# Cross-attention with RMS-normalised heads, then a top-4 mixture-of-experts feed-forward block

A Trainium2 kernel in raw Bass, and a series of changes to it. Each change is traced through the code, then its result is given.

The kernel handles four batches of 256 tokens, with a separate instruction stream for each engine and explicit semaphores between them. For each batch, `step` runs 16 half-steps `h`. TensorE computes scores, value products and the next batch's projections, ScalarE does the exponentials and PSUM copies, VectorE normalises and splits operands into high and low float32r parts, and GpSimd rounds the high parts and computes reciprocal square roots. A router then picks four of eight experts per token, and three matrix layers per expert add into `acc` under `gates`. Counted semaphores such as `qkv_ready`, `normed`, `parts_ready`, `c_full` and `c_free` order the engines, and `Links` makes an engine wait for its own earlier instructions.

## The inputs

The reference program's inputs, by name, type and shape:

~~~text
x: float32 [4, 256, 256]
ctx_2048: float32 [4, 256, 256]
L0_xattn_Wq: float32 [256, 256]
L0_xattn_Wk: float32 [256, 256]
L0_xattn_Wv: float32 [256, 256]
L0_ffn_router_w: float32 [256, 8]
L0_ffn_w1: float32 [8, 256, 512]
L0_ffn_w2: float32 [8, 512, 512]
L0_ffn_w3: float32 [8, 512, 256]
~~~

## The kernel

This version passes the check below.

~~~python
from contextlib import ExitStack
import concourse.bass as bass
import concourse.mybir as mybir
F32 = mybir.dt.float32
F32R = mybir.dt.float32r
I32 = mybir.dt.int32
ALU = mybir.AluOpType
ACT = mybir.ActivationFunctionType
AX = mybir.AxisListType.X
B, N, D = 4, 256, 256
P = 128
H, HD = 32, 8
TPB = N // P
T = B * TPB
KD = D // P
HQ = 4
Q = H // HQ
STRIP = 32
E, I, TOP = 8, 512, 4
KI = I // P
HALF = B * N // 2
HT = HALF // P
LN_EPS, RMS_EPS = 1e-5, 1e-6
SCALE = float(HD) ** -0.5
MAGIC = float(0x5F3759DF)
NEWTON = 3
PREP_AT = (0, 1, 2, 4, 5)
QK_AT = (0, 2, 3, 5, 6, 7, 8)
O_AT = (0, 1, 3, 4)
WARM = 12
W1C, W2C, W3C = KD * I, KI * I, KI * D
SPLIT = 512
C_USES = 5
NORMS0 = 4
XC0 = 5
V_PARTS = 2 * TPB
class Links:
    def __init__(self, eng, sem):
        self.eng, self.sem, self.n = eng, sem, 0
    def mark(self, ins):
        ins.then_inc(self.sem, 1)
        self.n += 1
        return self.n
    def wait(self, value):
        self.eng.wait_ge(self.sem, value)
    def after(self, ins):
        self.wait(self.mark(ins))
def build(nc, x, ctx, Wq, Wk, Wv, rw, w1, w2, w3, out):
    es = ExitStack()
    def sb(name, cols, dt=F32):
        return es.enter_context(nc.sbuf_tensor(name, [P, *cols], dt))
    def sem(name):
        return es.enter_context(nc.semaphore(name))
    with es:
        ident = sb("ident", [P])
        x_sb = sb("x_sb", [T, D])
        ctx_sb = sb("ctx_sb", [TPB, D])
        w_raw = sb("w_raw", [3, TPB, D])
        wT_hi, wT_lo = sb("wT_hi", [3, KD, D], F32R), sb("wT_lo", [3, KD, D], F32R)
        rw_sb = sb("rw_sb", [KD, P])
        rw_hi, rw_lo = sb("rw_hi", [KD, P], F32R), sb("rw_lo", [KD, P], F32R)
        before = sb("before", [E, E])
        stats1, mv1 = sb("stats1", [T, 6]), sb("mv1", [T, 2])
        a1, y1, t1 = sb("a1", [T]), sb("y1", [T]), sb("t1", [T])
        stats2, mv2 = sb("stats2", [TPB, 6]), sb("mv2", [TPB, 2])
        a2, y2, t2 = sb("a2", [TPB]), sb("y2", [TPB]), sb("t2", [TPB])
        ssq = sb("ssq", [2, TPB * H])
        a3, y3, t3 = sb("a3", [2, TPB * H]), sb("y3", [2, TPB * H]), sb("t3", [2, TPB * H])
        xn = sb("xn", [TPB, D])
        xT_hi, xT_lo = sb("xT_hi", [KD, N], F32R), sb("xT_lo", [KD, N], F32R)
        cT_hi, cT_lo = sb("cT_hi", [KD, N], F32R), sb("cT_lo", [KD, N], F32R)
        q_sb = sb("q_sb", [TPB, D])
        kv_sb = sb("kv_sb", [TPB, 2 * D])
        tmp = sb("tmp", [2, TPB * D])
        big = [sb(f"big{i}", [4, I], F32R) for i in range(4)]
        qk_part = [big[i][:].rearrange("p a b -> p (a b)") for i in range(2)]
        qkT = [big[2 + i] for i in range(2)]
        v_ext = sb("v_ext", [TPB, H, STRIP])
        probs = sb("probs", [2, HQ, TPB * N])
        oT = sb("oT", [Q, N])
        r_den = sb("r_den", [4, H // 2])
        att = sb("att", [TPB, D])
        x2n = sb("x2n", [TPB, D])
        acc = sb("acc", [T, D])
        x2T_hi, x2T_lo = sb("x2T_hi", [KD, T * P], F32R), sb("x2T_lo", [KD, T * P], F32R)
        logT = sb("logT", [T * P])
        logits = sb("logits", [T, E])
        row = sb("row", [4, T])
        pr = sb("pr", [T, E])
        silu_scratch = sb("silu_scratch", [1])
        gt = sb("gt", [T * E, E])
        eq = sb("eq", [T * E, E])
        gates = sb("gates", [T, E])
        raw = sb("raw", [W1C + W2C + W3C])
        w_hi, w_lo = sb("w_hi", [W1C + W2C + W3C], F32R), sb("w_lo", [W1C + W2C + W3C], F32R)
        silu = probs[:, 0]
        h1_hi, h1_lo, h2_hi, h2_lo = big[0], big[1], big[2], big[3]
        s_bank = [es.enter_context(nc.psum_tensor(f"s_bank{i}", [P, 512], F32)) for i in range(4)]
        pv_bank = es.enter_context(nc.psum_tensor("pv_bank", [P, 512], F32))
        bank_a = es.enter_context(nc.psum_tensor("bank_a", [P, 512], F32))
        bank_b = es.enter_context(nc.psum_tensor("bank_b", [P, 512], F32))
        bank_c = es.enter_context(nc.psum_tensor("bank_c", [P, 512], F32))
        out_bank = [pv_bank, bank_a, bank_b, bank_c]
        x_in, x_rest_in, ctx_in, (wq_in, wk_in, wv_in), rw_in = sem("x_in"), sem("x_rest_in"), sem("ctx_in"), [sem("wq_in"), sem("wk_in"), sem("wv_in")], sem("rw_in")
        w_in = [sem("w1_in"), sem("w2_in"), sem("w3_in")]
        ident_ready, v_const_ready, mask_ready = sem("ident_ready"), sem("v_const_ready"), sem("mask_ready")
        pool_zeroed = sem("pool_zeroed")
        dve_step, pool_step, act_step = sem("dve_step"), sem("pool_step"), sem("act_step")
        a_full, pro_full, hi_copied, xc_ready, qkv_ready = sem("a_full"), sem("pro_full"), sem("hi_copied"), sem("xc_ready"), sem("qkv_ready")
        b_full, b_free = sem("b_full"), sem("b_free")
        c_full, c_free = sem("c_full"), sem("c_free")
        mv1_ready, rstd1_ready, xn_ready = sem("mv1_ready"), sem("rstd1_ready"), sem("xn_ready")
        parts_ready, v_ready = sem("parts_ready"), sem("v_ready")
        normed, hi_ready, k_hi_ready, q_hi_ready = sem("normed"), sem("hi_ready"), sem("k_hi_ready"), sem("q_hi_ready")
        s_full, exp_done, pv_done, pv_free = sem("s_full"), sem("exp_done"), sem("pv_done"), sem("pv_free")
        mv2_ready, rstd2_ready, x2n_ready, x2T_ready = sem("mv2_ready"), sem("rstd2_ready"), sem("x2n_ready"), sem("x2T_ready")
        rw_split, gates_ready, shifted, exped = sem("rw_split"), sem("gates_ready"), sem("shifted"), sem("exped")
        w_hi_ready, w_lo_ready = [sem(f"w{m}_hi_ready") for m in (1, 2, 3)], [sem(f"w{m}_lo_ready") for m in (1, 2, 3)]
        z_full, rw_zeroed = sem("z_full"), sem("rw_zeroed")
        silu_ready, h_hi_ready, h_ready = sem("silu_ready"), sem("h_hi_ready"), sem("h_ready")
        o_full, o_free, out_done = sem("o_full"), sem("o_free"), sem("out_done")
        block = es.enter_context(nc.Block())
        QH = TPB * HQ
        ALL, FRONT, BACK = (0, Q), (0, Q // 2), (Q // 2, Q)
        def rows_of(v, quads):
            return v.rearrange("p (r d) -> p r d", d=HD)[:, quads[0] * QH:quads[1] * QH, :]
        def twice(s, quads):
            v = rows_of(tmp[:, s, :], quads)
            return v.unsqueeze(2).to_broadcast([P, v.shape[1], 2, HD])
        def part(s, lo, quads):
            v = qk_part[s].rearrange("p (r x) -> p r x", x=STRIP)[:, quads[0] * QH:quads[1] * QH, :]
            if s == 0:
                return v.rearrange("p r (c s d) -> p r c s d", s=2, d=HD)[:, :, :, lo, :]
            return v.rearrange("p r (s c d) -> p r s c d", s=2, d=HD)[:, :, lo, :, :]
        def qkv_at(b, s):
            return (3, 2)[s] if b == 0 else 3 * b + (1, 3)[s]
        def flat(v):
            return v[:].rearrange("p a b -> p (a b)")
        W_OFF = [0, W1C, W1C + W2C]
        W_COLS = [W1C, W2C, W3C]
        W_STEPS = [c // SPLIT for c in W_COLS]
        def parts_read(m, e):
            return ((z_full, 16 * e + 12), (z_full, 16 * e + 16), (o_full, T * (e + 1)))[m]
        @block.sync
        def _(sp):
            sp.dma_start(x_sb[:, 0:TPB, :], x[0].rearrange("(j p) d -> p j d", p=P)).then_inc(x_in, 16)
            sp.dma_start(w_raw[:, 1], Wk.rearrange("(o p) d -> p o d", p=P)).then_inc(wk_in, 16)
            sp.dma_start(w_raw[:, 0], Wq.rearrange("(o p) d -> p o d", p=P)).then_inc(wq_in, 16)
            sp.wait_ge(rw_zeroed, 1)
            sp.dma_start(rw_sb[:, :, 0:E], rw.rearrange("(k p) e -> p k e", p=P)).then_inc(rw_in, 16)
            def load_expert(e):
                for m, (w, k, width) in enumerate(((w1, KD, I), (w2, KI, I), (w3, KI, D))):
                    if not (isinstance(e, int) and e == 0):
                        sp.wait_ge(w_hi_ready[m], e * W_STEPS[m])
                        sp.wait_ge(w_lo_ready[m], e * W_STEPS[m])
                    src = w[bass.ds(e, 1)].rearrange("a (k p) n -> p (a k) n", p=P)
                    dst = raw[:, W_OFF[m]:W_OFF[m] + W_COLS[m]].rearrange("p (k n) -> p k n", n=width)
                    sp.dma_start(dst, src).then_inc(w_in[m], 16)
            load_expert(0)
            for b in range(1, B):
                if b == 1:
                    sp.wait_ge(pro_full, 1)
                else:
                    sp.wait_ge(a_full, 5 * (b - 2) + 2)
                sp.dma_start(ctx_sb[:], ctx[b].rearrange("(j p) d -> p j d", p=P)).then_inc(ctx_in, 16)
            with sp.Fori(1, E) as e:
                load_expert(e)
            for t in range(T):
                sp.wait_ge(o_free, (E - 1) * T + t + 1)
                sp.dma_start(out[t // TPB, (t % TPB) * P:(t % TPB + 1) * P, :], acc[:, t, :]).then_inc(out_done, 16)
            sp.wait_ge(out_done, 16 * T)
        @block.gpsimd
        def _(pool):
            links = Links(pool, pool_step)
            pool.memset(rw_sb[:], 0.0).then_inc(rw_zeroed, 1)
            pool.memset(ident[:], 0.0).then_inc(pool_zeroed, 1)
            pool.wait_ge(pool_zeroed, 1)
            pool.affine_select(out=ident[:], in_=ident[:], compare_op=ALU.not_equal, fill=1.0, base=0,
                               pattern=[[-1, P]], channel_multiplier=1).then_inc(ident_ready, 1)
            links.after(pool.memset(v_ext[:], 0.0))
            pool.memset(v_ext[:, :, :, HD:HD + 1], 1.0).then_inc(v_const_ready, 1)
            links.after(pool.memset(before[:], 0.0))
            for i in range(1, E):
                pool.memset(before[:, i, 0:i], 1.0).then_inc(mask_ready, 1)
            def rsqrt(a, y, t, src, mul, eps, done):
                links.after(pool.tensor_scalar(a, src, mul, eps, ALU.mult, ALU.add))
                links.after(pool.tensor_scalar(y.bitcast(I32), a.bitcast(I32), -0.5, MAGIC, ALU.mult, ALU.add))
                for n in range(NEWTON):
                    links.after(pool.tensor_tensor(t, y, y, ALU.mult))
                    links.after(pool.tensor_tensor(t, t, a, ALU.mult))
                    links.after(pool.tensor_scalar(t, t, -0.5, 1.5, ALU.mult, ALU.add))
                    last = pool.tensor_tensor(y, y, t, ALU.mult)
                    if n < NEWTON - 1:
                        links.after(last)
                last.then_inc(done, 1)
            def norm1(t0, t1_, done):
                pool.wait_ge(mv1_ready, t1_)
                rsqrt(a1[:, t0:t1_], y1[:, t0:t1_], t1[:, t0:t1_], mv1[:, t0:t1_, 1], 1.0, LN_EPS, done)
            def round_qk(b):
                pool.wait_ge(b_full, Q * b)
                for s in (1, 0):
                    pool.wait_ge(normed, NORMS0 + 2 * (b - 1) + (2 - s))
                    pool.tensor_scalar(part(s, 0, ALL), twice(s, ALL), 1.0, 0.0, ALU.mult, ALU.add).then_inc(hi_ready, 1)
            def round_half(n, quads):
                pool.wait_ge(normed, 2 * n + 1)
                pool.tensor_scalar(part(1, 0, quads), twice(1, quads), 1.0, 0.0, ALU.mult, ALU.add).then_inc(k_hi_ready, 1)
            def values(b, half):
                pool.wait_ge(qkv_ready, qkv_at(b, 1))
                if b == 0:
                    pool.wait_ge(v_const_ready, 1)
                else:
                    pool.wait_ge(pv_done, Q * (b - 1) + Q // 2 * (half + 1))
                heads = slice(half * H // 2, (half + 1) * H // 2)
                for c in range(TPB):
                    v = kv_sb[:, c, :].rearrange("p (h d s) -> p h d s", d=HD, s=2)[:, heads, :, 1]
                    pool.tensor_scalar(v_ext[:, c, heads, 0:HD], v, 1.0, 0.0, ALU.mult, ALU.add).then_inc(v_ready, 1)
            def norm2(b):
                pool.wait_ge(mv2_ready, TPB * (b + 1))
                rsqrt(a2[:], y2[:], t2[:], mv2[:, :, 1], 1.0, LN_EPS, rstd2_ready)
            def split(m):
                pool.wait_ge(w_in[m], 16)
                for s in range(W_STEPS[m]):
                    cols = slice(W_OFF[m] + s * SPLIT, W_OFF[m] + (s + 1) * SPLIT)
                    pool.tensor_scalar(w_hi[:, cols], raw[:, cols], 1.0, 0.0, ALU.mult, ALU.add).then_inc(w_hi_ready[m], 1)
            norm1(0, TPB, rstd1_ready)
            norm1(TPB, 2 * TPB, rstd1_ready)
            round_half(0, FRONT)
            values(0, 0)
            round_half(1, BACK)
            values(0, 1)
            norm1(2 * TPB, T, rstd1_ready)
            def step(b, first=False, last=False):
                if not first:
                    values(b, 1)
                    norm2(b - 1)
                if not last:
                    values(b + 1, 0)
                    round_qk(b + 1)
            step(0, first=True)
            for b in range(1, B):
                step(b, last=(b == B - 1))
            for m in range(3):
                split(m)
            norm2(B - 1)
        @block.scalar
        def _(act):
            act.dma_start(ctx_sb[:], ctx[0].rearrange("(j p) d -> p j d", p=P)).then_inc(ctx_in, 16)
            act.dma_start(w_raw[:, 2], Wv.rearrange("(o p) d -> p o d", p=P)).then_inc(wv_in, 16)
            act.dma_start(x_sb[:, TPB:, :].rearrange("p (b j) d -> p b j d", j=TPB),
                          x[1:].rearrange("b (j p) d -> p b j d", p=P)).then_inc(x_rest_in, 16)
            def hi_copy(dst, bank, sem, value):
                act.wait_ge(sem, value)
                act.activation(dst, bank[:], ACT.Copy).then_inc(hi_copied, 1)
            def copy_a(b, use, dst):
                if use == 2:
                    act.wait_ge(normed, NORMS0 + 2 * (b - 1))
                if use == 3:
                    act.wait_ge(v_ready, V_PARTS * b)
                act.wait_ge(a_full, 5 * (b - 1) + use + 1)
                act.activation(dst, bank_a[:], ACT.Copy).then_inc(qkv_ready, 1)
            def copy_pv(b, g):
                act.wait_ge(pv_done, Q * b + g + 1)
                if b > 0 and g in (0, 4):
                    act.wait_ge(c_full, C_USES * (b - 1) + (2 if g == 0 else 4))
                act.activation(oT[:, g, :], pv_bank[:, 0:N], ACT.Copy).then_inc(pv_free, 1)
            def step(b, last):
                for h in range(2 * Q):
                    g, pair = h // 2, h % 2
                    if pair == 0 and not (b == 0 and g < 2):
                        act.wait_ge(pv_done, Q * b + g - 1)
                    for r in (2 * pair, 2 * pair + 1):
                        act.wait_ge(s_full, HQ * (Q * b + g) + r + 1)
                        act.activation(probs[:, g % 2, r, :], s_bank[r][:], ACT.Exp, scale=SCALE).then_inc(exp_done, 1)
                    if pair == 1 and g > 0:
                        copy_pv(b, g - 1)
                    if pair == 1 and g == 0 and b > 0:
                        copy_pv(b - 1, Q - 1)
                    if not last and h in PREP_AT:
                        use = PREP_AT.index(h)
                        if use < 2:
                            hi_copy(flat((xT_hi, cT_hi)[use]), bank_a, a_full, 5 * b + use + 1)
                        else:
                            copy_a(b + 1, use, flat(q_sb) if use == 2 else kv_sb[:, use - 3, :])
                    if b == 0 and h == 0:
                        round_q(BACK, 1)
                if last:
                    act.activation(silu_scratch[:], ident[:, 0:1], ACT.Silu)
                    copy_pv(b, Q - 1)
            def round_q(quads, n):
                act.wait_ge(normed, 2 * n + 2)
                act.activation(part(0, 0, quads), twice(0, quads), ACT.Copy).then_inc(q_hi_ready, 1)
            for n, (dst, bank) in enumerate(((cT_hi, bank_b), (wT_hi[:, 1], s_bank[0]), (wT_hi[:, 2], s_bank[1]), (wT_hi[:, 0], s_bank[2]))):
                hi_copy(dst[:].rearrange("p a b -> p (a b)"), bank, pro_full, n + 1)
            for n, (dst, bank) in enumerate(((kv_sb[:, 0, :], s_bank[3]), (None, None), (kv_sb[:, 1, :], pv_bank), (flat(q_sb), bank_c))):
                if dst is None:
                    hi_copy(flat(xT_hi), bank_a, pro_full, 6)
                    continue
                act.wait_ge(pro_full, 5 + n)
                act.activation(dst, bank[:], ACT.Copy).then_inc(qkv_ready, 1)
            round_q(FRONT, 0)
            for b in range(B):
                step(b, b == B - 1)
            def hidden(first, hi):
                for m in range(KI):
                    act.wait_ge(z_full, first + m + 1)
                    if not (isinstance(first, int) and first == 0):
                        act.wait_ge(h_ready, first + m - 3)
                    act.activation(silu[:, m, :], s_bank[m][:], ACT.Silu).then_inc(silu_ready, 1)
                    act.activation(hi[:, m, :], s_bank[m][:], ACT.Silu).then_inc(h_hi_ready, 1)
            def split(m, e):
                act.wait_ge(w_in[m], 16 * (e + 1))
                act.wait_ge(*parts_read(m, e - 1))
                for s in range(W_STEPS[m]):
                    cols = slice(W_OFF[m] + s * SPLIT, W_OFF[m] + (s + 1) * SPLIT)
                    act.activation(w_hi[:, cols], raw[:, cols], ACT.Copy).then_inc(w_hi_ready[m], 1)
            def expert(e, first=False, last=False):
                hidden(16 * e + 4, h2_hi)
                hidden(16 * e + 8, h1_hi)
                if first:
                    act.wait_ge(shifted, 1)
                    act.activation(pr[:], pr[:], ACT.Exp).then_inc(exped, 1)
                if not last:
                    split(0, e + 1)
                hidden(16 * e + 12, h2_hi)
                if not last:
                    hidden(16 * e + 16, h1_hi)
                    split(1, e + 1)
                    split(2, e + 1)
            hidden(0, h1_hi)
            expert(0, first=True)
            with act.Fori(1, E - 1) as e:
                expert(e)
            expert(E - 1, last=True)
        @block.vector
        def _(dve):
            links = Links(dve, dve_step)
            def lo_copy(dst, bank, hi, n):
                dve.wait_ge(hi_copied, n + 1)
                dve.tensor_tensor(dst, bank[:], hi.bitcast(F32), ALU.subtract).then_inc(xc_ready, 1)
            def stats(t0, t1_):
                dve.wait_ge(x_in if t0 == 0 else x_rest_in, 16)
                for t in range(t0, t1_):
                    done = links.mark(dve.bn_stats(stats1[:, t, :], x_sb[:, t, :]))
                links.wait(done)
                for t in range(t0, t1_):
                    dve.bn_aggr(mv1[:, t, :], stats1[:, t, :]).then_inc(mv1_ready, 1)
            def x_norm(b):
                dve.wait_ge(rstd1_ready, min(b, 2) + 1)
                for j in range(TPB):
                    t = TPB * b + j
                    dve.tensor_scalar(xn[:, j, :], x_sb[:, t, :],
                                      mv1[:, t, 0:1], y1[:, t:t + 1],
                                      ALU.subtract, ALU.mult).then_inc(xn_ready, 1)
            q_in = q_sb[:].rearrange("p j (g h d) -> p g j h d", h=HQ, d=HD)
            k_in = kv_sb[:].rearrange("p c (g h d s) -> p g c h d s", h=HQ, d=HD, s=2)[:, :, :, :, :, 0]
            def by_head(s, quads):
                return tmp[:, s, :].rearrange("p (g j h d) -> p g j h d", j=TPB, h=HQ, d=HD)[:, quads[0]:quads[1]]
            def heads(v, quads):
                return v[:, :, quads[0] * QH:quads[1] * QH]
            def squares(b, s, quads):
                dve.wait_ge(qkv_ready, qkv_at(b, s))
                if b > 0:
                    dve.wait_ge(parts_ready, NORMS0 + 2 * (b - 1))
                v = (q_in, k_in)[s][:, quads[0]:quads[1]]
                links.after(dve.tensor_tensor(by_head(s, quads), v, v, ALU.mult))
                return links.mark(dve.tensor_reduce(ssq[:, s, quads[0] * QH:quads[1] * QH], rows_of(tmp[:, s, :], quads), AX, ALU.add))
            def rms_start(quads):
                a, y = heads(a3, quads), heads(y3, quads)
                links.after(dve.tensor_scalar(a, heads(ssq, quads), 1.0 / HD, RMS_EPS, ALU.mult, ALU.add))
                links.after(dve.tensor_scalar(y.bitcast(I32), a.bitcast(I32), -0.5, MAGIC, ALU.mult, ALU.add))
            def rms_newton(quads):
                a, y, t = heads(a3, quads), heads(y3, quads), heads(t3, quads)
                links.after(dve.tensor_tensor(t, y, y, ALU.mult))
                links.after(dve.scalar_tensor_tensor(t, t, -0.5, a, ALU.mult, ALU.mult))
                links.after(dve.scalar_tensor_tensor(y, t, 1.5, y, ALU.add, ALU.mult))
            def normalize(s, quads):
                n = quads[1] - quads[0]
                r = y3[:, s, :].rearrange("p (g j h) -> p g j h", j=TPB, h=HQ)[:, quads[0]:quads[1]]
                dve.tensor_tensor(by_head(s, quads), (q_in, k_in)[s][:, quads[0]:quads[1]],
                                  r.unsqueeze(4).to_broadcast([P, n, TPB, HQ, HD]), ALU.mult).then_inc(normed, 1)
            def part_lo(s, quads, sem, value):
                dve.wait_ge(sem, value)
                dve.tensor_tensor(part(s, 1, quads), twice(s, quads), part(s, 0, quads).bitcast(F32),
                                  ALU.subtract).then_inc(parts_ready, 1)
            def evac_b(b, g):
                dve.wait_ge(b_full, Q * b + g + 1)
                if b > 0:
                    dve.wait_ge(s_full, HQ * (Q * (b - 1) + g + 1))
                dve.tensor_copy(qkT[g // 4][:, g % 4, :], bank_b[:]).then_inc(b_free, 1)
            def divide(b, half, j):
                use = 2 * half + j
                dve.wait_ge(c_full, C_USES * b + use + 1)
                o = bank_c[:].rearrange("p (h s) -> p h s", s=STRIP)
                links.after(dve.reciprocal(r_den[:, use, :], o[:, :, HD]))
                dst = att[:, j, half * P:(half + 1) * P].rearrange("p (h d) -> p h d", d=HD)
                den = r_den[:, use, :].unsqueeze(2).to_broadcast([P, H // 2, HD])
                dve.tensor_tensor(dst, o[:, :, 0:HD], den, ALU.mult).then_inc(c_free, 1)
            def residual(b):
                dve.wait_ge(c_free, C_USES * b + 4)
                tiles = slice(TPB * b, TPB * (b + 1))
                done = links.mark(dve.tensor_tensor(acc[:, tiles, :], att[:], x_sb[:, tiles, :], ALU.add))
                links.wait(done)
                for j in range(TPB):
                    done = links.mark(dve.bn_stats(stats2[:, j, :], acc[:, TPB * b + j, :]))
                links.wait(done)
                for j in range(TPB):
                    dve.bn_aggr(mv2[:, j, :], stats2[:, j, :]).then_inc(mv2_ready, 1)
            def x2_norm(b):
                dve.wait_ge(rstd2_ready, b + 1)
                for j in range(TPB):
                    dve.tensor_scalar(x2n[:, j, :], acc[:, TPB * b + j, :],
                                      mv2[:, j, 0:1], y2[:, j:j + 1], ALU.subtract, ALU.mult).then_inc(x2n_ready, 1)
            def x2_parts(b):
                dve.wait_ge(c_full, C_USES * b + 5)
                cols = slice(N * b, N * (b + 1))
                full = bank_c[:].rearrange("p (k n) -> p k n", k=KD)
                links.after(dve.tensor_copy(x2T_hi[:, :, cols], full))
                dve.tensor_tensor(x2T_lo[:, :, cols], full, x2T_hi[:, :, cols].bitcast(F32), ALU.subtract).then_inc(c_free, 1)
            def split(m, e):
                dve.wait_ge(w_in[m], 16 * (e + 1))
                if not (isinstance(e, int) and e == 0):
                    dve.wait_ge(*parts_read(m, e - 1))
                for s in range(W_STEPS[m]):
                    cols = slice(W_OFF[m] + s * SPLIT, W_OFF[m] + (s + 1) * SPLIT)
                    dve.wait_ge(w_hi_ready[m], W_STEPS[m] * e + s + 1)
                    dve.tensor_tensor(w_lo[:, cols], raw[:, cols], w_hi[:, cols].bitcast(F32),
                                      ALU.subtract).then_inc(w_lo_ready[m], 1)
            def step(b, first=False, last=False):
                for h in range(2 * Q):
                    if h in QK_AT:
                        evac_b(b, QK_AT.index(h) + 1)
                    if not first:
                        if h in O_AT:
                            use = O_AT.index(h)
                            divide(b - 1, use // 2, use % 2)
                        if h == 5:
                            residual(b - 1)
                    if last:
                        if h == 9:
                            x2_norm(b - 1)
                        if h == 11:
                            x2_parts(b - 1)
                        if h in (8, 10, 12):
                            split(h // 2 - 4, 0)
                        if h in (13, 14):
                            divide(b, 0, h - 13)
                        continue
                    if h == 0:
                        lo_copy(flat(xT_lo), bank_a, flat(xT_hi), XC0 + 2 * b)
                        if first:
                            normalize(1, BACK)
                            normalize(0, BACK)
                    if h == 1:
                        lo_copy(flat(cT_lo), bank_a, flat(cT_hi), XC0 + 2 * b + 1)
                        if first:
                            part_lo(1, BACK, k_hi_ready, 2)
                            part_lo(0, BACK, q_hi_ready, 2)
                    if first and h == 4:
                        stats(2 * TPB, T)
                    if h == 3:
                        q_done = squares(b + 1, 0, ALL)
                    if h == 7:
                        k_done = squares(b + 1, 1, ALL)
                        links.wait(max(k_done, q_done))
                        rms_start(ALL)
                    if h in (8, 9, 10):
                        rms_newton(ALL)
                    if h == 10:
                        normalize(1, ALL)
                        normalize(0, ALL)
                    if h == 11 and not first:
                        x2_norm(b - 1)
                    if h == 12:
                        part_lo(1, ALL, hi_ready, 2 * b + 1)
                    if h == 13:
                        part_lo(0, ALL, hi_ready, 2 * b + 2)
                        if first:
                            dve.wait_ge(rw_in, 16)
                            links.after(dve.tensor_copy(rw_hi[:], rw_sb[:]))
                            dve.tensor_tensor(rw_lo[:], rw_sb[:], rw_hi[:].bitcast(F32), ALU.subtract).then_inc(rw_split, 1)
                    if h == 14:
                        evac_b(b + 1, 0)
                        if not first:
                            x2_parts(b - 1)
                        if b + 2 < B:
                            x_norm(b + 2)
            stats(0, TPB)
            for n, (lo, bank, hi) in enumerate(((cT_lo, bank_b, cT_hi), (wT_lo[:, 1], s_bank[0], wT_hi[:, 1]), (wT_lo[:, 2], s_bank[1], wT_hi[:, 2]))):
                lo_copy(flat(lo), bank, flat(hi), n)
            x_norm(0)
            lo_copy(flat(wT_lo[:, 0]), s_bank[2], flat(wT_hi[:, 0]), 3)
            stats(TPB, 2 * TPB)
            lo_copy(flat(xT_lo), bank_a, flat(xT_hi), 4)
            squares(0, 1, ALL)
            links.wait(squares(0, 0, ALL))
            rms_start(ALL)
            for _ in range(NEWTON):
                rms_newton(ALL)
            normalize(1, FRONT)
            normalize(0, FRONT)
            part_lo(1, FRONT, k_hi_ready, 1)
            part_lo(0, FRONT, q_hi_ready, 1)
            evac_b(0, 0)
            x_norm(1)
            step(0, first=True)
            for b in range(1, B):
                step(b, last=(b == B - 1))
            def hidden(first, hi, lo, chunks=range(KI)):
                for m in chunks:
                    dve.wait_ge(silu_ready, first + m + 1)
                    dve.wait_ge(h_hi_ready, first + m + 1)
                    dve.tensor_tensor(lo[:, m, :], silu[:, m, :], hi[:, m, :].bitcast(F32), ALU.subtract).then_inc(h_ready, 1)
            def combine(e, t):
                for j in range(HT):
                    tile = HT * t + j
                    dve.wait_ge(o_full, T * e + tile + 1)
                    dve.scalar_tensor_tensor(acc[:, tile, :], out_bank[j][:, 0:D], gates[:, tile, bass.ds(e, 1)],
                                             acc[:, tile, :], ALU.mult, ALU.add).then_inc(o_free, 1)
            def expert(e, first=False, last=False):
                if first:
                    hidden(4, h2_hi, h2_lo, range(1))
                    x2_parts(B - 1)
                    hidden(4, h2_hi, h2_lo, range(1, KI))
                else:
                    hidden(16 * e + 4, h2_hi, h2_lo)
                hidden(16 * e + 8, h1_hi, h1_lo)
                if first:
                    router()
                if not last:
                    split(0, e + 1)
                combine(e, 0)
                hidden(16 * e + 12, h2_hi, h2_lo)
                if not last:
                    hidden(16 * e + 16, h1_hi, h1_lo)
                    split(1, e + 1)
                combine(e, 1)
                if not last:
                    split(2, e + 1)
            def router():
                le = [P, T, E]
                for half in range(2):
                    dve.wait_ge(c_full, C_USES * B + half + 1)
                    dve.tensor_copy(logT[0:E, half * HALF:(half + 1) * HALF], (bank_b, bank_c)[half][0:E, :]).then_inc(c_free, 1)
                dve.wait_ge(c_full, C_USES * B + 3)
                dve.tensor_copy(flat(logits), bank_c[:, 0:T * E]).then_inc(c_free, 1)
                dve.wait_ge(c_free, C_USES * B + 3)
                links.after(dve.tensor_reduce(row[:, 0, :], logits[:], AX, ALU.max))
                dve.tensor_tensor(pr[:], logits[:], row[:, 0, :].unsqueeze(2).to_broadcast(le), ALU.subtract).then_inc(shifted, 1)
                dve.wait_ge(exped, 1)
                links.after(dve.tensor_reduce(row[:, 1, :], pr[:], AX, ALU.add))
                links.after(dve.reciprocal(row[:, 2, :], row[:, 1, :]))
                links.after(dve.tensor_tensor(pr[:], pr[:], row[:, 2, :].unsqueeze(2).to_broadcast(le), ALU.mult))
                other = pr[:].unsqueeze(2).to_broadcast([P, T, E, E])
                own = pr[:].unsqueeze(3).to_broadcast([P, T, E, E])
                v4 = lambda m: m[:].rearrange("p (t i) j -> p t i j", i=E)
                links.mark(dve.tensor_tensor(v4(gt), other, own, ALU.is_gt))
                links.after(dve.tensor_tensor(v4(eq), other, own, ALU.is_equal))
                dve.wait_ge(mask_ready, E - 1)
                links.after(dve.tensor_tensor(v4(eq), v4(eq), before[:].unsqueeze(1).to_broadcast([P, T, E, E]), ALU.mult))
                links.after(dve.tensor_tensor(gt[:], gt[:], eq[:], ALU.add))
                g = flat(gates)
                links.after(dve.tensor_reduce(g, gt[:], AX, ALU.add))
                links.after(dve.tensor_scalar(g, g, float(TOP), None, ALU.is_lt))
                links.after(dve.tensor_tensor(pr[:], pr[:], gates[:], ALU.mult))
                links.after(dve.tensor_reduce(row[:, 3, :], pr[:], AX, ALU.add))
                links.after(dve.reciprocal(row[:, 1, :], row[:, 3, :]))
                links.after(dve.tensor_tensor(gates[:], pr[:], row[:, 1, :].unsqueeze(2).to_broadcast(le), ALU.mult))
            divide(B - 1, 1, 0)
            hidden(0, h1_hi, h1_lo, (0,))
            divide(B - 1, 1, 1)
            hidden(0, h1_hi, h1_lo, (1,))
            residual(B - 1)
            hidden(0, h1_hi, h1_lo, (2, 3))
            x2_norm(B - 1)
            expert(0, first=True)
            with dve.Fori(1, E - 1) as e:
                expert(e)
            expert(E - 1, last=True)
        @block.tensor
        def _(pe):
            def transpose(bank, src):
                for j in range(TPB):
                    for c in range(KD):
                        last = pe.transpose(bank[:, c * N + j * P:c * N + (j + 1) * P], src[:, j, c * P:(c + 1) * P], ident[:])
                return last
            def project(bank_cols, hi, lo, tok, w0, w1_):
                for k in range(KD):
                    for i, (v, w) in enumerate(((hi, wT_hi), (hi, wT_lo), (lo, wT_hi))):
                        last = pe.matmul(bank_cols, v[:, k, tok], w[:, w0:w1_, k, :], start=(k == 0 and i == 0),
                                         stop=(k == KD - 1 and i == 2))
                return last
            def project_kv(bank, c):
                return project(bank[:], cT_hi, cT_lo, slice(c * P, (c + 1) * P), 1, 3)
            def project_q(bank):
                for j in range(TPB):
                    last = project(bank[:, j * D:(j + 1) * D], xT_hi, xT_lo, slice(j * P, (j + 1) * P), 0, 1)
                return last
            def prep(b, use):
                if use == 0:
                    pe.wait_ge(qkv_ready, 3 * b)
                    pe.wait_ge(xn_ready, TPB * (b + 1))
                    last = transpose(bank_a, xn)
                elif use == 1:
                    pe.wait_ge(xc_ready, XC0 + 2 * b - 1)
                    pe.wait_ge(ctx_in, 16 * (b + 1))
                    last = transpose(bank_a, ctx_sb)
                elif use == 2:
                    pe.wait_ge(xc_ready, XC0 + 2 * b)
                    last = project_q(bank_a)
                else:
                    pe.wait_ge(qkv_ready, 3 * b + use - 2)
                    last = project_kv(bank_a, use - 3)
                last.then_inc(a_full, 1)
            def qk_transpose(b, g):
                if g == 0:
                    pe.wait_ge(parts_ready, 2 if b == 0 else NORMS0 + 2 * b)
                if b == 0 and g == Q // 2:
                    pe.wait_ge(parts_ready, NORMS0)
                if not (b == 0 and g == 0):
                    pe.wait_ge(b_free, Q * b + g)
                for s in range(2):
                    for j in range(TPB):
                        v = qk_part[s][:, (TPB * g + j) * P:(TPB * g + j + 1) * P].bitcast(F32)
                        last = pe.transpose(bank_b[:, s * N + j * P:s * N + (j + 1) * P], v, ident[:])
                last.then_inc(b_full, 1)
            def scores(b, g, pair):
                if pair == 0:
                    pe.wait_ge(b_free, Q * b + g + 1)
                for c in range(TPB):
                    for r in (2 * pair, 2 * pair + 1):
                        if c == 0 and not (b == 0 and g == 0):
                            pe.wait_ge(exp_done, HQ * (Q * b + g - 1) + r + 1)
                        rows = slice(STRIP * r, STRIP * (r + 1))
                        qk = qkT[g // 4][rows, g % 4, :]
                        last = pe.matmul(s_bank[r][:, c * N:(c + 1) * N], qk[:, N + c * P:N + (c + 1) * P], qk[:, 0:N],
                                         start=True, stop=True)
                        if c == TPB - 1:
                            last.then_inc(s_full, 1)
            def values(b, g, c):
                if c == 0:
                    if g % (Q // 2) == 0:
                        pe.wait_ge(v_ready, V_PARTS * b + TPB * (1 + g // (Q // 2)))
                    if not (b == 0 and g == 0):
                        pe.wait_ge(pv_free, Q * b + g)
                    pe.wait_ge(exp_done, HQ * (Q * b + g + 1))
                for r in range(HQ):
                    rows = slice(STRIP * r, STRIP * (r + 1))
                    last = pe.matmul(pv_bank[rows, 0:N], v_ext[:, c, HQ * g + r, :], probs[:, g % 2, r, c * N:(c + 1) * N],
                                     start=(c == 0), stop=(c == TPB - 1), tile_position=(0, STRIP * r))
                if c == TPB - 1:
                    last.then_inc(pv_done, 1)
            def before_c(u):
                if u > 0:
                    pe.wait_ge(c_free, u)
            def o_transpose(b, half, j):
                before_c(C_USES * b + 2 * half + j)
                pe.wait_ge(pv_free, Q * b + 4 * (half + 1))
                for g in range(4):
                    last = pe.transpose(bank_c[:, g * P:(g + 1) * P], oT[:, 4 * half + g, j * P:(j + 1) * P], ident[:])
                last.then_inc(c_full, 1)
            def x2_transpose(b):
                pe.wait_ge(x2n_ready, TPB * (b + 1))
                before_c(C_USES * b + 4)
                for j in range(TPB):
                    for k in range(KD):
                        last = pe.transpose(bank_c[:, k * N + j * P:k * N + (j + 1) * P], x2n[:, j, k * P:(k + 1) * P], ident[:])
                last.then_inc(c_full, 1)
            def weights(m, k, width, first, cols):
                at = slice(W_OFF[m] + k * width + first, W_OFF[m] + k * width + first + cols)
                return w_hi[:, at], w_lo[:, at]
            def layer(m, e, t, chunk, rhs_hi, rhs_lo, ks, cols, chunks=range(KI)):
                for n in chunks:
                    if isinstance(chunk, int) and chunk == 0:
                        pe.wait_ge(exp_done, HQ * (Q * B - 1) + n + 1)
                    else:
                        pe.wait_ge(h_hi_ready, chunk + n - 3)
                    for k in range(ks):
                        if m == 1 and n == 0:
                            pe.wait_ge(h_ready, chunk + k - 3)
                        hi, lo = weights(m, k, I, n * P, P)
                        for i, (w, r) in enumerate(((hi, rhs_hi), (hi, rhs_lo), (lo, rhs_hi))):
                            last = pe.matmul(s_bank[n][:], w, r[:, k, cols], start=(k == 0 and i == 0),
                                             stop=(k == ks - 1 and i == 2))
                    last.then_inc(z_full, 1)
            def layer1(e, t, chunks=range(KI)):
                if t == 0 and 0 in chunks:
                    pe.wait_ge(w_lo_ready[0], W_STEPS[0] * (e + 1))
                layer(0, e, t, 16 * e + 8 * t, x2T_hi, x2T_lo, KD, slice(t * HALF, (t + 1) * HALF), chunks)
            def step(b, first=False, last=False):
                for h in range(2 * Q):
                    g, pair = h // 2, h % 2
                    scores(b, g, pair)
                    if h in QK_AT:
                        qk_transpose(b, QK_AT.index(h) + 1)
                    if not last and h == 14:
                        qk_transpose(b + 1, 0)
                    if g > 0:
                        values(b, g - 1, pair)
                    elif not first:
                        values(b - 1, Q - 1, pair)
                    if not first and h in O_AT:
                        use = O_AT.index(h)
                        o_transpose(b - 1, use // 2, use % 2)
                    if not first and h == (11 if last else 13):
                        x2_transpose(b - 1)
                    if last and h in (13, 14):
                        o_transpose(b, 0, h - 13)
                    if not last and h in PREP_AT:
                        prep(b + 1, PREP_AT.index(h))
                if last:
                    layer1(0, 0, (0,))
                    values(b, Q - 1, 0)
                    values(b, Q - 1, 1)
            def keep_warm(n):
                for _ in range(n):
                    pe.transpose(s_bank[0][:, 0:P], ident[:], ident[:])
            pe.wait_ge(ident_ready, 1)
            keep_warm(WARM)
            for bank, src, arrived, value in ((bank_b, ctx_sb, ctx_in, 16), (s_bank[0], w_raw[:, 1], wk_in, 16),
                                              (s_bank[1], w_raw[:, 2], wv_in, 16), (s_bank[2], w_raw[:, 0], wq_in, 16)):
                pe.wait_ge(arrived, value)
                transpose(bank, src).then_inc(pro_full, 1)
            pe.wait_ge(xc_ready, 3)
            project_kv(s_bank[3], 0).then_inc(pro_full, 1)
            pe.wait_ge(xn_ready, TPB)
            transpose(bank_a, xn).then_inc(pro_full, 1)
            project_kv(pv_bank, 1).then_inc(pro_full, 1)
            pe.wait_ge(xc_ready, XC0)
            project_q(bank_c).then_inc(pro_full, 1)
            pe.wait_ge(normed, 1)
            keep_warm(WARM // 2)
            qk_transpose(0, 0)
            step(0, first=True)
            for b in range(1, B):
                step(b, last=(b == B - 1))
            def layer2(e, t, chunks=range(KI)):
                if t == 0 and 0 in chunks:
                    pe.wait_ge(w_lo_ready[1], W_STEPS[1] * (e + 1))
                layer(1, e, t, 16 * e + 8 * t + 4, h1_hi, h1_lo, KI, slice(0, HALF), chunks)
            def layer3(e, t, tiles=range(HT), ks=range(KI)):
                if t == 0 and 0 in tiles:
                    pe.wait_ge(w_lo_ready[2], W_STEPS[2] * (e + 1))
                for j in tiles:
                    n = T * e + HT * t + j
                    if not (isinstance(n, int) and n < HT) and ks[0] == 0:
                        pe.wait_ge(o_free, n - HT + 1)
                    for k in ks:
                        if j == 0:
                            pe.wait_ge(h_ready, 16 * e + 8 * t + 4 + k + 1)
                        whi, wlo = weights(2, k, D, 0, D)
                        tok = slice(j * P, (j + 1) * P)
                        for i, (h, w) in enumerate(((h2_hi, whi), (h2_hi, wlo), (h2_lo, whi))):
                            last = pe.matmul(out_bank[j][:, 0:D], h[:, k, tok], w, start=(k == 0 and i == 0),
                                             stop=(k == KI - 1 and i == 2))
                    if ks[-1] == KI - 1:
                        last.then_inc(o_full, 1)
            def router():
                pe.wait_ge(rw_split, 1)
                for half in range(2):
                    for k in range(KD):
                        for i, (w, r) in enumerate(((rw_hi, x2T_hi), (rw_hi, x2T_lo), (rw_lo, x2T_hi))):
                            last = pe.matmul((bank_b, bank_c)[half][:], w[:, k, :], r[:, k, half * HALF:(half + 1) * HALF],
                                             start=(k == 0 and i == 0), stop=(k == KD - 1 and i == 2))
                    last.then_inc(c_full, 1)
            def router_transpose():
                before_c(C_USES * B + 2)
                for t in range(T):
                    last = pe.transpose(bank_c[:, t * E:(t + 1) * E], logT[0:E, t * P:(t + 1) * P], ident[0:E, 0:E])
                last.then_inc(c_full, 1)
            def expert(e, first=False, last=False):
                if first:
                    layer2(e, 0, range(2))
                    x2_transpose(B - 1)
                    layer2(e, 0, range(2, KI))
                    before_c(C_USES * B)
                else:
                    layer2(e, 0)
                layer1(e, 1)
                if first:
                    router()
                    layer3(e, 0, (0, 1))
                    router_transpose()
                    layer3(e, 0, (2,))
                    before_c(C_USES * B + 3)
                    layer3(e, 0, (3,))
                else:
                    layer3(e, 0)
                layer2(e, 1)
                if last:
                    layer3(e, 1, ks=range(KI - 1))
                    layer3(e, 1, ks=(KI - 1,))
                else:
                    layer1(e + 1, 0)
                    layer3(e, 1)
            layer1(0, 0, (1,))
            o_transpose(B - 1, 1, 0)
            layer1(0, 0, (2,))
            o_transpose(B - 1, 1, 1)
            layer1(0, 0, (3,))
            expert(0, first=True)
            with pe.Fori(1, E - 1) as e:
                expert(e)
            expert(E - 1, last=True)
_INS = ['x', 'ctx_2048', 'L0_xattn_Wq', 'L0_xattn_Wk', 'L0_xattn_Wv', 'L0_ffn_router_w', 'L0_ffn_w1', 'L0_ffn_w2', 'L0_ffn_w3']
def kernel(**inputs):
    import numpy as np
    import concourse.bacc as bacc
    from concourse.bass_utils import run_bass_kernel_spmd
    nc = bacc.Bacc("TRN2", target_bir_lowering=False, num_devices=1)
    arrays, args = {}, []
    for name in _INS:
        a = np.ascontiguousarray(inputs[name])
        arrays[f"in_{name}"] = a
        args.append(nc.dram_tensor(f"in_{name}", a.shape, mybir.dt.from_np(a.dtype), kind="ExternalInput").ap())
    out = nc.dram_tensor("out", (B, N, D), F32, kind="ExternalOutput").ap()
    build(nc, *args, out)
    result = run_bass_kernel_spmd(nc, [arrays], core_ids=[0])
    return result.results[0]["out"]
~~~

## The check

Each version is built for the chip and then run in the instruction-level simulator with its race detector on. The run must end, and the outputs must be finite and agree with the reference within bounds. A version can fail by a data race (a PSUM bank conflict among them), a semaphore race, a deadlock, NaN or inf, wrong values, a read of memory that it has not written, or a refusal by the build. The simulator fills memory that was never written with NaN and refuses most reads of bytes that still belong to an earlier tile.

## Change 1, to the kernel above

~~~diff
--- before.py
+++ after.py
@@ -357,13 +357,14 @@
                 return tmp[:, s, :].rearrange("p (g j h d) -> p g j h d", j=TPB, h=HQ, d=HD)[:, quads[0]:quads[1]]
             def heads(v, quads):
                 return v[:, :, quads[0] * QH:quads[1] * QH]
-            def squares(b, s, quads):
-                dve.wait_ge(qkv_ready, qkv_at(b, s))
+            def squares(b, s, j):
+                dve.wait_ge(qkv_ready, qkv_at(b, s) - (TPB - 1 - j if s == 1 else 0))
                 if b > 0:
                     dve.wait_ge(parts_ready, NORMS0 + 2 * (b - 1))
-                v = (q_in, k_in)[s][:, quads[0]:quads[1]]
-                links.after(dve.tensor_tensor(by_head(s, quads), v, v, ALU.mult))
-                return links.mark(dve.tensor_reduce(ssq[:, s, quads[0] * QH:quads[1] * QH], rows_of(tmp[:, s, :], quads), AX, ALU.add))
+                v, sq = (q_in, k_in)[s][:, :, j], by_head(s, ALL)[:, :, j]
+                links.after(dve.tensor_tensor(sq, v, v, ALU.mult))
+                out = ssq[:, s, :].rearrange("p (g j h) -> p g j h", j=TPB, h=HQ)[:, :, j]
+                return links.mark(dve.tensor_reduce(out, sq, AX, ALU.add))
             def rms_start(quads):
                 a, y = heads(a3, quads), heads(y3, quads)
                 links.after(dve.tensor_scalar(a, heads(ssq, quads), 1.0 / HD, RMS_EPS, ALU.mult, ALU.add))
@@ -458,12 +459,14 @@
                     if first and h == 4:
                         stats(2 * TPB, T)
                     if h == 3:
-                        q_done = squares(b + 1, 0, ALL)
-                    if h == 7:
-                        k_done = squares(b + 1, 1, ALL)
-                        links.wait(max(k_done, q_done))
+                        squares(b + 1, 0, 0)
+                        squares(b + 1, 0, 1)
+                    if h == 5:
+                        squares(b + 1, 1, 0)
+                    if h == 6:
+                        links.wait(squares(b + 1, 1, 1))
                         rms_start(ALL)
-                    if h in (8, 9, 10):
+                    if h in (7, 8, 9):
                         rms_newton(ALL)
                     if h == 10:
                         normalize(1, ALL)
@@ -491,8 +494,9 @@
             lo_copy(flat(wT_lo[:, 0]), s_bank[2], flat(wT_hi[:, 0]), 3)
             stats(TPB, 2 * TPB)
             lo_copy(flat(xT_lo), bank_a, flat(xT_hi), 4)
-            squares(0, 1, ALL)
-            links.wait(squares(0, 0, ALL))
+            for s, j in ((1, 0), (1, 1), (0, 0), (0, 1)):
+                done = squares(0, s, j)
+            links.wait(done)
             rms_start(ALL)
             for _ in range(NEWTON):
                 rms_newton(ALL)
~~~

The change splits `squares` by token tile `j`, with its own `qkv_ready` threshold per `kv_sb` half, and moves the K-side squares, `rms_start` and `rms_newton` to earlier values of `h`. Two things are to be checked: whether each threshold covers the slice of `q_sb` or `kv_sb` that `squares` reads, and whether the VectorE waits at `h == 5` and `h == 6` depend only on work that can already proceed.

`k_in` keeps the token half of `kv_sb` as its third axis, so `(q_in, k_in)[s][:, :, j]` with `s == 1` reads only `kv_sb[:, j]`. ScalarE raises `qkv_ready` for `kv_sb[:, 0]`, `kv_sb[:, 1]`, `q_sb` in batch 0, and for `q_sb`, `kv_sb[:, 0]`, `kv_sb[:, 1]` in later batches. The K thresholds are 1 and 2, then `3b + 2` and `3b + 3`. The Q thresholds stay 3 and `3b + 1`, and one copy fills all of `q_sb`. Every threshold is the count at which its slice is written.

In step `b` the `h == 5` wait needs `copy_a` use 3 and `prep(b + 1, 3)`, both at `h == 4` of their queues. What these need from VectorE ends with `divide(b - 1, 1, 0)` at `h == 3`, or in step 0, which has no `divide`, with `evac_b(0, 2)` at `h == 2`. The `h == 6` wait needs use 4 at `h == 5`, behind `qk_transpose(b, 4)`, which needs `evac_b(b, 3)` from `h == 3`. Neither wait depends on later VectorE work.

`links.wait` on the last reduce counts the earlier ones too, so `ssq` is whole for `rms_start`, and the third `rms_newton` at `h == 9` precedes `normalize` at `h == 10`.

Verdict: it passes the check.

Result: the version passed the check.

## Change 2, to the kernel above

~~~diff
--- before.py
+++ after.py
@@ -429,11 +429,17 @@
                 for h in range(2 * Q):
                     if h in QK_AT:
                         evac_b(b, QK_AT.index(h) + 1)
+                    if first and h == 0:
+                        normalize(1, BACK)
+                        normalize(0, BACK)
+                    if first and h == 2:
+                        part_lo(1, BACK, k_hi_ready, 2)
+                        part_lo(0, BACK, q_hi_ready, 2)
                     if not first:
                         if h in O_AT:
                             use = O_AT.index(h)
                             divide(b - 1, use // 2, use % 2)
-                        if h == 5:
+                        if h == 4:
                             residual(b - 1)
                     if last:
                         if h == 9:
~~~

The change inserts `normalize` calls on `BACK` at `h == 0` and `part_lo` calls on `BACK` at `h == 2` of the first step, and moves `residual` from `h == 5` to `h == 4`. Two things are to be checked: whether all four `divide` calls precede `residual` in VectorE's order, and whether the totals of `normed` and `parts_ready` match the thresholds their waiters use.

`O_AT` holds 0, 1, 3 and 4, and within one `h` the `divide` stands above `residual`. At `h == 4` VectorE issues `divide(b - 1, 1, 1)` first, and `residual` waits for that batch's fourth `c_free`. The order holds.

The old `BACK` calls under `h == 0` and `h == 1` are still there. `FRONT` leaves `normed` at 2; the new `normalize(1, BACK)` makes it 3. GpSimd's `round_half(1, BACK)` waits for 3 and then reads the back half of `tmp[:, 1, :]`. VectorE goes on to `lo_copy`, which waits only for `hi_copied`, and to the old `normalize(1, BACK)`, which writes those columns of `tmp` again. The furthest GpSimd work it has waited for is `round_half(0, FRONT)`, through `k_hi_ready` 1. Nothing puts this write after that read: a data race on `tmp`.

A second fault is the surplus: `normed` and `parts_ready` reach 6 instead of 4, so `round_qk(1)`, waiting for 5 and 6, can round values not yet normalised. It comes later, because it first waits for `b_full` 8, which needs `evac_b(0, 6)` at `h == 7`.

Verdict: it fails with a data race.

Result: the version failed with a data race.

~~~text
RaceCondition: Single-core race (core 0)
WRITE(tmp) without proper synchronization with prior op READ(tmp) which is Pool instruction #50, but this WRITE is only synchronized with Pool instructions through #47.
Prior Instruction I-194 :  PL TensorScalarPtr wait:S[normed]>=3 out=[dt.float32r@big1_set+1024:[[2048, 128], [32, 32], [1, 16]]] in=[dt.float32@tmp_set+768:[[1024, 128], [8, 32], [0, 2], [1, 8]], 1, 0] op0=AluOpType.mult reverse0=False op1=AluOpType.add reverse1=False apply_transpose=False is_tensor_scalar_addr=False is_scalar_tensor_tensor=False is_tensor_tensor_scan=False negate_second_output=False  update:S[k_hi_ready]++1
[cut]
~~~

## Change 3, to the kernel above

~~~diff
--- before.py
+++ after.py
@@ -565,10 +565,10 @@
                 links.after(dve.tensor_reduce(row[:, 3, :], pr[:], AX, ALU.add))
                 links.after(dve.reciprocal(row[:, 1, :], row[:, 3, :]))
                 links.after(dve.tensor_tensor(gates[:], pr[:], row[:, 1, :].unsqueeze(2).to_broadcast(le), ALU.mult))
+            hidden(0, h1_hi, h1_lo, (0,))
             divide(B - 1, 1, 0)
-            hidden(0, h1_hi, h1_lo, (0,))
+            hidden(0, h1_hi, h1_lo, (1,))
             divide(B - 1, 1, 1)
-            hidden(0, h1_hi, h1_lo, (1,))
             residual(B - 1)
             hidden(0, h1_hi, h1_lo, (2, 3))
             x2_norm(B - 1)
@@ -727,8 +727,9 @@
             project_kv(pv_bank, 1).then_inc(pro_full, 1)
             pe.wait_ge(xc_ready, XC0)
             project_q(bank_c).then_inc(pro_full, 1)
+            keep_warm(WARM)
             pe.wait_ge(normed, 1)
-            keep_warm(WARM // 2)
+            keep_warm(WARM)
             qk_transpose(0, 0)
             step(0, first=True)
             for b in range(1, B):
~~~

The change puts `hidden` chunks 0 and 1 each ahead of one of the two last `divide` calls on VectorE, and lengthens the `keep_warm` runs around the `normed` wait on TensorE. Two things are to be checked: whether each moved `hidden` chunk can finish without a `divide` placed after it, and whether every reader of `s_bank[0]` is done before the added `keep_warm` overwrites it.

Chunk `m` of `hidden(0, ...)` on VectorE waits for `silu_ready` and `h_hi_ready` at `m + 1`. ScalarE raises both after `z_full` reaches `m + 1`, with no `h_ready` wait because `first` is 0. TensorE gives `z_full` 1 in `layer1(0, 0, (0,))` and 2 in `layer1(0, 0, (1,))`, both ahead of `o_transpose(B - 1, 1, 0)`. ScalarE's preceding `copy_pv(B - 1, Q - 1)` needs `pv_done` 32, also raised ahead of that transpose. Chunk 0 therefore needs neither late `divide`, and chunk 1 does not need `divide(B - 1, 1, 1)`.

In the prologue `s_bank[0]` holds the transposed `w_raw[:, 1]`. Its readers are the copy into `wT_hi[:, 1]` and the `lo_copy` into `wT_lo[:, 1]`, which waits for `hi_copied` 2 and raises `xc_ready` to 2. TensorE waits for `xc_ready` 3, and for `XC0`, 5, before `project_q`, so both readers have finished when the added `keep_warm(WARM)` writes. No engine reads its output, and it touches no semaphore. After the two `keep_warm` runs the next writer is `scores(0, 0, 0)` with `start=True`; the Trainium skill's page "TensorE: Matmul & The Clock Gate" says matmuls complete in program order.

Verdict: it passes the check.

Result: the version passed the check.
